# A change to a kernel

A Trainium2 kernel in Tile. Each change is traced through the code before it is run; then its result is given, and at the end why.

## The inputs

From the reference program:

~~~python
kernel_name = 'mk_prb_d1_jaxref_r8_d39e0a'
_drawn_inputs = setup_inputs
def setup_inputs(seed: int=0):
    np.random.seed(seed)
    _w = jnp.asarray
    def _L0_attn_setup():
        import jax, jax.numpy as jnp
        import numpy as np
        NUM_BUCKETS = 63
        def _rp_bucket(N):
            rel = jnp.arange(N)[None, :] - jnp.arange(N)[:, None]
            half = NUM_BUCKETS // 2
            return (jnp.clip(rel, -half, half) + half).astype(jnp.int32)
        key = jax.random.key(seed)
        ks = jax.random.split(key, 7)
        B, N, C, H = (4, 128, 128, 16)
        hd = C // H
        g = lambda k, shp, sc: jax.random.normal(k, shp, jnp.float32) * sc
        return {'x': g(ks[0], (B, N, C), 1.0), 'w_qkv': g(ks[1], (3 * C, C), C ** (-0.5)), 'w_proj': g(ks[2], (C, C), C ** (-0.5)), 'b_proj': jnp.zeros((C,), jnp.float32), 'rpe_q_table': g(ks[3], (H, hd, NUM_BUCKETS), 0.02), 'rpe_k_table': g(ks[4], (H, hd, NUM_BUCKETS), 0.02), 'rpe_v_table': g(ks[5], (H, NUM_BUCKETS, hd), 0.02)}
    _L0_attn_in = _L0_attn_setup()
    def _L0_ffn_setup():
        import jax, jax.numpy as jnp
        import numpy as np
        E = 64
        K = 6
        CAP = 64
        ROUTE_SCALE = 1.0
        key = jax.random.key(seed)
        ks = jax.random.split(key, 9)
        B, S, D, I = (2, 128, 128, 88)
        SI = 2 * I
        s = 0.02
        return {'x': jax.random.normal(ks[0], (B, S, D), jnp.float32), 'gate_w': jax.random.normal(ks[1], (E, D), jnp.float32) * s, 'gate_b': jnp.zeros((E,), jnp.float32), 'w1': jax.random.normal(ks[2], (E, I, D), jnp.float32) * s, 'w2': jax.random.normal(ks[3], (E, D, I), jnp.float32) * s, 'w3': jax.random.normal(ks[4], (E, I, D), jnp.float32) * s, 'ws1': jax.random.normal(ks[5], (SI, D), jnp.float32) * s, 'ws2': jax.random.normal(ks[6], (D, SI), jnp.float32) * s, 'ws3': jax.random.normal(ks[7], (SI, D), jnp.float32) * s}
    _L0_ffn_in = _L0_ffn_setup()
    _d = {'L0_attn_x': _L0_attn_in['x'], 'L0_attn_w_qkv': _L0_attn_in['w_qkv'], 'L0_attn_w_proj': _L0_attn_in['w_proj'], 'L0_attn_b_proj': _L0_attn_in['b_proj'], 'L0_attn_rpe_q_table': _L0_attn_in['rpe_q_table'], 'L0_attn_rpe_k_table': _L0_attn_in['rpe_k_table'], 'L0_attn_rpe_v_table': _L0_attn_in['rpe_v_table'], 'L0_ffn_gate_w': _L0_ffn_in['gate_w'], 'L0_ffn_gate_b': _L0_ffn_in['gate_b'], 'L0_ffn_w1': _L0_ffn_in['w1'], 'L0_ffn_w2': _L0_ffn_in['w2'], 'L0_ffn_w3': _L0_ffn_in['w3'], 'L0_ffn_ws1': _L0_ffn_in['ws1'], 'L0_ffn_ws2': _L0_ffn_in['ws2'], 'L0_ffn_ws3': _L0_ffn_in['ws3']}
    _x0 = _d['L0_attn_x']
    _d['L0_attn_x'] = jax.random.normal(jax.random.fold_in(jax.random.key(seed), 1), (4, 1024, 128), dtype=_x0.dtype)
    del _x0
    return _d
def setup_inputs(seed=0):
    import zlib
    import numpy as np
    out = dict(_drawn_inputs(seed))
    spreads = {'L0_attn_b_proj': (0.0, 0.367), 'L0_ffn_gate_b': (0.0, 0.8)}
    factors = {'L0_attn_rpe_q_table': 39.96,
     'L0_attn_rpe_k_table': 64.0,
     'L0_attn_rpe_v_table': 16.493,
     'L0_ffn_gate_w': 8.0,
     'L0_ffn_w1': 8.0,
     'L0_ffn_w2': 8.0,
     'L0_ffn_w3': 8.0,
     'L0_ffn_ws1': 8.0,
     'L0_ffn_ws2': 8.0,
     'L0_ffn_ws3': 8.0}
    for name, (base, spread) in spreads.items():
        noise = np.random.default_rng([zlib.crc32(name.encode()), seed]).standard_normal(out[name].shape)
        drawn = base * np.exp(spread * noise) if base else spread * noise
        out[name] = jnp.asarray(drawn.astype(out[name].dtype))
    for name, factor in factors.items():
        out[name] = (out[name] * factor).astype(out[name].dtype)
    return out
~~~

## The kernel

This version passes the check below. Parts that the changes do not touch are left out, as marked.

~~~python
from contextlib import ExitStack
import numpy as np
import concourse.bass as bass
import concourse.tile as tile
from concourse import mybir
from concourse._compat import with_exitstack
F32 = mybir.dt.float32
I32 = mybir.dt.int32
AF = mybir.ActivationFunctionType
ALU = mybir.AluOpType
AX = mybir.AxisListType
P = 128
B, N, C = 4, 1024, 128
T = B * N
H, HD = 16, 8
PAD = 32
NP = N + 2 * PAD
SCALE = HD ** -0.5
EXT = 191
NEG = -1.0e30
E, TOPK, CAP, FI, SI = 64, 6, 64, 88, 176
UNITS = 16
SLOTS = 32
@with_exitstack
def attention_moe_kernel(ctx: ExitStack, tc: tile.TileContext, ins: dict, out: bass.AP):
    nc = tc.nc
    pe, act, dve, pool = nc.tensor, nc.scalar, nc.vector, nc.gpsimd
    ctx.enter_context(tc.manual_schedule(engines={mybir.EngineType.PE}))
    def mm(o, lhsT, rhs, start, stop=True):
        pe.matmul(o, lhsT, rhs, start=start, stop=stop, skip_group_check=True)
    def flip(o, in_, start):
# ... lines 32 to 41 stand in the diff
        eng.dma_start(t, src)
        return t
    xacc = cp.tile([P, T // P, C], F32, name="xacc")
    x_t = ins["x"].rearrange("(n p) c -> p n c", p=P)
    for b in range(B):
        (nc.sync if b % 2 == 0 else nc.scalar).dma_start(xacc[:, 8 * b : 8 * b + 8, :], x_t[:, 8 * b : 8 * b + 8, :])
# ... lines 48 to 60 stand in the diff
    wv = load("w_v", nc.sync)
    wp = load("w_proj", nc.sync)
    rv_ul = cp.tile([P, 2, 4, 36], F32, name="rv_ul")
    nc.sync.dma_start(rv_ul.rearrange("p a g r -> p (a g r)"), ins["rv_ul"].partition_broadcast(P))
    b_proj = cp.tile([P, C], F32, name="b_proj")
# ... lines 66 to 79 stand in the diff
            selv = sel.rearrange("p (h r) -> p h r", r=32)
            for r, s in cols:
# ... lines 82 to 88 stand in the diff
    s_d = nc.dram_tensor("s_rows", (2, 4, N), F32).ap()
    r_d = nc.dram_tensor("r_rows", (2, 4, N), F32).ap()
    def rows_of(d, b):
        return d[N * b : N * b + N, :].rearrange("(n p) c -> p n c", p=P)
    xnT = cp.tile([P, B, NP], F32, name="xnT")
    pool.memset(xnT[:, :, 0:PAD], 0.0)
    pool.memset(xnT[:, :, PAD + N : NP], 0.0)
    def layer_norm(b):
        mv = wk.tile([P, 8, 2], F32, tag="mv", name=f"mv{b}")
        for t in range(8):
            st = wk.tile([P, 6], F32, tag="st", name=f"st{b}_{t}", bufs=4)
            dve.bn_stats(st, xacc[:, 8 * b + t, :])
            dve.bn_aggr(mv[:, t, :], st)
        rstd = wk.tile([P, 8], F32, tag="rstd", name=f"rstd{b}")
# ... lines 103 to 109 stand in the diff
            flip(px[:, t // 4, 128 * (t % 4) : 128 * (t % 4) + 128], xn, t % 4 == 0)
        xv = xacc[:, 8 * b : 8 * b + 8, :]
        pool.tensor_tensor(xv, xv, b_proj.unsqueeze(1).to_broadcast([P, 8, C]), ALU.add)
        nc.sync.dma_start(rows_of(xs_d, b)[:, :, 0:C], xr)
        act.copy(xnT[:, b, PAD : PAD + N], px.rearrange("p c i -> p (c i)"))
    gather_i = cp.tile([CAP, E], I32, name="gather_i")
    scatter_i = cp.tile([CAP, E], I32, name="scatter_i")
    def zero_rows():
        zero = wk.tile([P, 8, C], F32, tag="o", name="zero", bufs=2)
        pool.memset(zero, 0.0)
        nc.sync.dma_start(xs_d[T : T + 1, :], zero.rearrange("p n c -> p (n c)")[0:1, 0 : C + E])
        for b in range(B):
# ... lines 122 to 131 stand in the diff
        dve.tensor_tensor(sc, lg, red[:, 0].unsqueeze(2).to_broadcast([P, 8, E]), ALU.subtract)
        act.activation(sc, sc, AF.Exp)
        yield
        dve.tensor_reduce(red[:, 1], sc, axis=AX.X, op=ALU.add)
        dve.reciprocal(red[:, 1], red[:, 1])
        dve.tensor_tensor(sc, sc, red[:, 1].unsqueeze(2).to_broadcast([P, 8, E]), ALU.mult)
        nc.sync.dma_start(rows_of(xs_d, b)[:, :, C : C + E], sc)
        bi = rp.tile([P, 8, E], F32, tag="bi", name=f"bi{b}")
        mr = rp.tile([P, 8, E], F32, tag="mr", name=f"mr{b}")
        dve.tensor_tensor(bi, sc, gb.unsqueeze(1).to_broadcast([P, 8, E]), ALU.add)
        for k in range(TOPK):
            yield
            dve.reduce_max(red[:, 0], bi, axis=AX.X)
            dve.tensor_tensor(mr, bi, red[:, 0].unsqueeze(2).to_broadcast([P, 8, E]), ALU.is_equal)
            dve.tensor_tensor(mr, mr, back.unsqueeze(1).to_broadcast([P, 8, E]), ALU.mult)
# ... lines 147 to 153 left out
        pk = psum(f"pkey{b}")
        for t in range(8):
            mm(pk[kr, t // 4, 128 * (t % 4) : 128 * (t % 4) + 128], mr[:, t, :], ident, t % 4 == 0)
        act.copy(key[kr, N * (b % 2) : N * (b % 2) + N], pk[kr].rearrange("p c i -> p (c i)"))
        yield
    def slots(rp, key, slot_c):
        part = rp.tile([P, CAP], F32, name="part")
        both = rp.tile([E, 2, CAP], F32, name="both")
        first = rp.tile([E, CAP], F32, name="first")
        for k in range(CAP // 8):
            dve.max(part[:, 8 * k : 8 * k + 8], key)
            dve.match_replace(key, part[:, 8 * k : 8 * k + 8], key, 0.0)
            yield
        for k in range(2):
            nc.sync.dma_start(both[:, k, :], part[E * k : E * k + E, :])
        yield
        flat = both.rearrange("e k c -> e (k c)")
# ... lines 171 to 182 stand in the diff
        yield
    def routing_setup(rp):
        gw = load("gate_w", nc.sync, p=rp)
        gb = rp.tile([P, E], F32, name="gb")
        nc.sync.dma_start(gb, ins["gate_b"].partition_broadcast(P))
        back = rp.tile([P, E], F32, name="back")
        nc.sync.dma_start(back, ins["back"].partition_broadcast(P))
        tok_val = load("tok_val", nc.sync, p=rp)
        slot_c = load("slot_c", nc.sync, p=rp)
        key = rp.tile([P, T // 2], F32, name="key")
        return key, gw, gb, back, tok_val, slot_c
# ... lines 194 to 200 stand in the diff
    def load_experts(mp, q):
        es = slice(4 * q, 4 * q + 4)
        w1 = mp.tile([C, 4, FI], F32, tag="w1", name=f"w1_{q}")
        w3 = mp.tile([C, 4, FI], F32, tag="w3", name=f"w3_{q}")
        w2 = mp.tile([FI, 4, C], F32, tag="w2", name=f"w2_{q}")
        nc.sync.dma_start(w1, ins["w1"][:, es, :])
        nc.sync.dma_start(w3, ins["w3"][:, es, :])
        nc.sync.dma_start(w2, ins["w2"][:, es, :])
        xg = mp.tile([CAP, 4, C + E], F32, tag="xg", name=f"xg{q}")
        for e in range(4):
            pool.indirect_dma_start(
                out=xg[:, e, :], out_offset=None, in_=xs_d[:, :],
                in_offset=bass.IndirectOffsetOnAxis(ap=gather_i[:, 4 * q + e : 4 * q + e + 1], axis=0),
# ... lines 214 to 239 stand in the diff
                in_=yw[:, e, :], in_offset=None, compute_op=ALU.add,
            )
        yield
    def shared(mp, k):
        b, c = divmod(k, 2)
        xc = xnT[:, b, PAD + 512 * c : PAD + 512 * c + 512]
        zs = wk.tile([FI, 2, 512], F32, tag="zs", name=f"zs{k}", bufs=1)
        for f in range(2):
# ... lines 248 to 277 stand in the diff
        nc.sync.dma_start(wt, bass.AP(ins["rv_ext"].tensor, 4 * hg * EXT * HD, [[HD, P], [EXT * HD, 4], [1, 512]]))
        return wt
    one9 = cp.tile([P, 288], F32, name="one9")
    nc.scalar.dma_start(one9, ins["one9"].partition_broadcast(P))
    v0s = []
    for k in range(2):
        v0 = cp.tile([P, 2, 4, 32], F32, name=f"v0_{k}")
        pool.memset(v0, 0.0)
        v0s.append(v0)
    def project(u, U):
        hg, b = divmod(u, B)
# ... lines 289 to 310 stand in the diff
            mm(pv[:, t // 8, 36 * (t % 8) : 36 * (t % 8) + 36], xnT[:, b, 64 * t : 64 * t + 128], wvg, t % 8 == 0)
        for m in range(8):
            o = 288 + 36 * (m % 4)
            mm(pv[:, m // 4, o : o + 36], xnT[:, b, PAD + 128 * m : PAD + 128 * m + 128], wvg, False)
        vn = wk.tile([P, 16, 36], F32, tag="vn", name=f"vn{u}")
        vf = wk.tile([P, 2, 8, 36], F32, tag="vf", name=f"vf{u}")
        dve.tensor_tensor(vn.rearrange("p (c n) r -> p c (n r)", c=2), pv[:, :, 0:288],
                          one9.unsqueeze(1).to_broadcast([P, 2, 288]), ALU.add)
        v0 = v0s[u % 2]
        for a in range(2):
            far = pv[:, :, 288:432].rearrange("p c (n r) -> p c n r", r=36)
            rv = rv_ul[:, a, hg, :]
# ... lines 323 to 398 stand in the diff
            for e in range(2):
# ... lines 400 to 457 stand in the diff
        k0 = 128 * m
        first = m == 0
        for a, i0, i1 in ((0, 0, k0 + 64), (1, k0 + 64, N)):
            s, t = max(i0, lo), min(i1, hi)
            if s >= t:
                continue
            for p in range(2):
                for e, h in heads(p):
                    v = U.v0[:, a, h, :] if m == 0 else U.vf[:, a, m, 9 * h : 9 * h + 9]
                    w = 32 if m == 0 else 9
                    mm(U.acc[32 * h : 32 * h + w, s - lo : t - lo], v, et[p][:, e, s - lo : t - lo], first)
            first = False
    def near_exp(u, U, c):
        for p in range(2):
            mb = wk.tile([P, 2, 512], F32, tag="mb", name=f"mb{u}_{p}_{c}", bufs=1)
            d = m_d[u % 2]
            nc.sync.dma_start(mb, bass.AP(d.tensor, (u % 2) * 4 * N + 2 * p * N + 512 * c, [[0, P], [N, 2], [1, 512]]))
            nt = U.nt[p, c]
# ... lines 476 to 496 stand in the diff
        nc.sync.dma_start(s_d[k], o.rearrange("(h r) i -> h r i", r=32)[:, 8, :])
        rs = wk.tile([P, 32], F32, tag="rs", name=f"rs{u}")
# ... lines 499 to 512 stand in the diff
            mm(pp[:, t // 4, 128 * (t % 4) : 128 * (t % 4) + 128], o[:, 128 * t : 128 * t + 128], wp[:, hg, :], t % 4 == 0)
        xv = xacc[:, 8 * b : 8 * b + 8, :].rearrange("p n c -> p (n c)")
        dve.tensor_tensor(xv, xv, pp.rearrange("p c i -> p (c i)"), ALU.add)
        yield
    route_ctx = ExitStack()
    rp = route_ctx.enter_context(tc.tile_pool(name="route", bufs=1))
    layer_norm(0)
    routing = routing_setup(rp)
    units = [Unit() for _ in range(UNITS)]
    tabs, wts = {0: score_tables(0)}, {}
    mp = None
    loaded = {}
    def side(u):
        if u < 0:
            zero_rows()
            for b in range(1, B):
                layer_norm(b)
                yield
        elif u < 4:
            yield from route(u, rp, *routing)
            if u == 3:
                yield from slots(rp, routing[0], routing[5])
        k = u - 5
        if 3 < u < 12:
            for q in (2 * k + 2, 2 * k + 3):
                loaded[q] = load_experts(mp, q)
        if 0 <= k < 8:
            for q in (2 * k, 2 * k + 1):
                yield from experts(mp, q, *loaded.pop(q))
            yield from shared(mp, k)
    def woven(*lists):
        done, at = [0] * len(lists), [0] * len(lists)
        while True:
            left = [j for j in range(len(lists)) if at[j] < len(lists[j])]
            if not left:
                return
            j = min(left, key=lambda j: done[j])
            width, emit = lists[j][at[j]]
# ... lines 551 to 615 stand in the diff
            project(u + 2, units[u + 2])
            if (u + 2) % B == 0:
                tabs[(u + 2) // B] = score_tables((u + 2) // B)
        if V and (u + 1) % B == 0:
            wts[(u + 1) // B] = value_table((u + 1) // B)
    project(0, units[0])
    for u in range(-1, UNITS):
        period(u)
        if u == 3:
            route_ctx.close()
            mp = ctx.enter_context(tc.tile_pool(name="moe", bufs=2))
    for _ in finish(UNITS - 1, units[UNITS - 1]):
# ... lines 628 to 634 stand in the diff
def constants():
    f = np.float32
    p = np.arange(P)
    d = {"ident": np.eye(P, dtype=f)}
    h8, d8 = p // HD, p % HD
    sel = np.zeros((P, 512), f)
    sel[p, 32 * h8 + d8] = 1.0
# ... lines 642 to 662 stand in the diff
    d["slot_c"] = np.arange(CAP, dtype=f)[:, None]
    return d
def layouts(a):
    d = {}
    d["x"] = a["L0_attn_x"].reshape(T, C)
    w = a["L0_attn_w_qkv"]
    d["w_q"], d["w_k"] = w[0:C], w[C : 2 * C]
    d["w_v"] = np.pad(w[2 * C :].T.reshape(C, H, HD), ((0, 0), (0, 0), (0, 1))).reshape(C, H * 9)
    wp = a["L0_attn_w_proj"].T.reshape(4, 4, HD, C)
    d["w_proj"] = np.pad(wp, ((0, 0), (0, 0), (0, 24), (0, 0))).reshape(4, P, C).transpose(1, 0, 2)
    d["b_proj"] = a["L0_attn_b_proj"]
    rq, rk, rv = (a[f"L0_attn_rpe_{n}_table"] for n in "qkv")
    d["tab_ends"] = np.stack([rk[:, :, 0], rk[:, :, 62], rq[:, :, 0], rq[:, :, 62]], -1).reshape(P, 4)
    ext = (EXT - 63) // 2
# ... lines 677 to 701 left out
~~~

## The check

Each version is built for the chip and then run in the instruction-level simulator with its race detector on. The run must end, and the outputs must be finite and agree with the reference within bounds. A version can fail by a data race, a semaphore race, a deadlock, NaN or inf, wrong values, a read of memory that it has not written, or a refusal by the build. The simulator fills memory that was never written with NaN and refuses most reads of bytes that still belong to an earlier tile. Tile gives a tile its slot at its first write; tiles of one tag take their slots in the order in which the code first writes them, while other ready work may be reordered; a deadlock over slots is found when the kernel is built.

## Change 1, to the kernel above

~~~diff
--- before.py
+++ after.py
@@ -32,10 +32,13 @@
         pe.matmul(o, in_, ident, start=start, stop=True, is_transpose=True, skip_group_check=True)
     cp = ctx.enter_context(tc.tile_pool(name="const", bufs=1))
     wk = ctx.enter_context(tc.tile_pool(name="work", bufs=2))
-    ps = ctx.enter_context(tc.tile_pool(name="ps", bufs=3, space=bass.MemoryType.PSUM))
-    pacc = ctx.enter_context(tc.tile_pool(name="acc", bufs=2, space=bass.MemoryType.PSUM))
+    ps2 = ctx.enter_context(tc.tile_pool(name="ps2", bufs=2, space=bass.MemoryType.PSUM))
+    ps1 = ctx.enter_context(tc.tile_pool(name="ps1", bufs=3, space=bass.MemoryType.PSUM))
+    pacc = ctx.enter_context(tc.tile_pool(name="acc", bufs=1, space=bass.MemoryType.PSUM))
     def psum(name):
-        return ps.tile([P, 2, 512], F32, tag="ps", name=name)
+        return ps2.tile([P, 2, 512], F32, tag="ps2", name=name)
+    def bank(name):
+        return ps1.tile([P, 512], F32, tag="ps1", name=name)
     def load(name, eng, src=None, shape=None, p=None):
         src = ins[name] if src is None else src
         t = (p or cp).tile(list(src.shape) if shape is None else shape, F32, tag=name, name=name)
@@ -48,13 +51,10 @@
     ident = load("ident", nc.scalar)
     eps = cp.tile([P, 1], F32, name="eps")
     dve.memset(eps, 1e-5)
-    rep_sel = load("rep_sel", nc.scalar)
     mask_q = load("mask_q", nc.scalar)
     mask_k = load("mask_k", nc.scalar)
-    mask_s = load("mask_s", nc.scalar)
     s_sel = load("s_sel", nc.scalar)
     scl_u = load("scl_u", nc.scalar)
-    ck = load("ck", nc.scalar)
     pat_u = load("pat_u", nc.scalar)
     pat_l = load("pat_l", nc.scalar)
     pat_k = load("pat_k", nc.scalar)
@@ -66,14 +66,16 @@
     nc.sync.dma_start(b_proj, ins["b_proj"].partition_broadcast(P))
     wq = cp.tile([P, 512], F32, name="wq")
     wkk = cp.tile([P, 512], F32, name="wkk")
+    wqr = cp.tile([P, 512], F32, name="wqr")
+    wkr = cp.tile([P, 512], F32, name="wkr")
     with tc.tile_pool(name="setup", bufs=1) as sp:
         bm = load("head_mask", nc.sync, p=sp)
         tabs = load("tab_ends", nc.sync, p=sp)
         diff = sp.tile([P, 1], F32, name="diff")
         dve.tensor_sub(diff, tabs[:, 0:1], tabs[:, 1:2])
-        for name, w_sb, cols in (
-            ("q", wq, ((9, tabs[:, 1:2]), (11, diff))),
-            ("k", wkk, ((10, tabs[:, 2:3]), (12, tabs[:, 3:4]))),
+        for name, w_sb, w_rep, cols in (
+            ("q", wq, wqr, ((9, tabs[:, 1:2]), (11, diff))),
+            ("k", wkk, wkr, ((10, tabs[:, 2:3]), (12, tabs[:, 3:4]))),
         ):
             w_nat = load("w_" + name, nc.sync, p=sp)
             sel = load("sel_" + name, nc.scalar, p=sp)
@@ -82,7 +84,10 @@
                 dve.tensor_scalar(selv[:, :, r], bm, s, SCALE, ALU.mult, ALU.mult)
             pw = psum("p_w" + name)
             mm(pw[:, 0, :], w_nat, sel, True)
+            rep = load("rep_" + name, nc.scalar, p=sp)
+            mm(pw[:, 1, :], w_nat, rep, True)
             dve.tensor_copy(w_sb, pw[:, 0, :])
+            act.copy(w_rep, pw[:, 1, :])
     xs_d = nc.dram_tensor("xs_rows", (T + 1, C + E), F32).ap()
     y_d = nc.dram_tensor("y_rows", (T + CAP, C), F32).ap()
     m_d = nc.dram_tensor("m_rows", (2, 4, N), F32).ap()
@@ -103,7 +108,7 @@
         act.activation(rstd, mv[:, :, 1], AF.Sqrt, bias=eps)
         dve.reciprocal(rstd, rstd)
         px = psum(f"pxT{b}")
-        xr = wk.tile([P, 8, C], F32, tag="et", name=f"xr{b}", bufs=3)
+        xr = wk.tile([P, 8, C], F32, tag="et", name=f"xr{b}", bufs=4)
         for t in range(8):
             xn = xr[:, t, :]
             dve.tensor_scalar(xn, xacc[:, 8 * b + t, :], mv[:, t, 0:1], rstd[:, t : t + 1], ALU.subtract, ALU.mult)
@@ -122,10 +127,10 @@
             nc.sync.dma_start(rows_of(y_d, b), zero)
         nc.sync.dma_start(y_d[T : T + CAP, :], zero[0:CAP, 0, :])
     def route(b, rp, key, gw, gb, back, tok_val, slot_c):
-        pg = psum(f"pg{b}")
+        pg = bank(f"pg{b}")
         for t in range(8):
-            mm(pg[:, 0, E * t : E * t + E], xnT[:, b, PAD + 128 * t : PAD + 128 * t + 128], gw, t == 0)
-        lg = pg[:, 0, :].rearrange("p (t e) -> p t e", e=E)
+            mm(pg[:, E * t : E * t + E], xnT[:, b, PAD + 128 * t : PAD + 128 * t + 128], gw, t == 0)
+        lg = pg.rearrange("p (t e) -> p t e", e=E)
         sc = rp.tile([P, 8, E], F32, tag="sc", name=f"sc{b}")
         red = rp.tile([P, 2, 8], F32, tag="red", name=f"red{b}", bufs=2)
         dve.reduce_max(red[:, 0], lg, axis=AX.X)
@@ -171,12 +176,12 @@
         for k in range(CAP // 8):
             dve.max(first[:, 8 * k : 8 * k + 8], flat)
             dve.match_replace(flat, first[:, 8 * k : 8 * k + 8], flat, 0.0)
-        pf = psum("pfirst")
-        mm(pf[0:CAP, 0, 0:E], first, ident[0:E, 0:E], True)
+        pf = bank("pfirst")
+        mm(pf[0:CAP, 0:E], first, ident[0:E, 0:E], True)
         tok = rp.tile([CAP, E], F32, name="tok")
         miss = rp.tile([CAP, E], F32, name="miss")
-        dve.tensor_scalar(tok, pf[0:CAP, 0, 0:E], -1.0, float(T), ALU.mult, ALU.add)
-        dve.tensor_scalar(miss, pf[0:CAP, 0, 0:E], 0.0, slot_c, ALU.is_equal, ALU.mult)
+        dve.tensor_scalar(tok, pf[0:CAP, 0:E], -1.0, float(T), ALU.mult, ALU.add)
+        dve.tensor_scalar(miss, pf[0:CAP, 0:E], 0.0, slot_c, ALU.is_equal, ALU.mult)
         dve.tensor_copy(gather_i, tok)
         dve.tensor_tensor(miss, miss, tok, ALU.add)
         dve.tensor_copy(scatter_i, miss)
@@ -194,7 +199,7 @@
     ws1 = load("ws1", nc.sync)
     ws3 = load("ws3", nc.sync)
     ws2 = load("ws2", nc.sync)
-    def silu_mul(mp, o, h1, h3, shape, tag):
+    def silu_mul(o, h1, h3):
         act.activation(o, h1, AF.Tanh, scale=0.5)
         dve.scalar_tensor_tensor(o, o, 1.0, h1, ALU.add, ALU.mult)
         dve.scalar_tensor_tensor(o, o, 0.5, h3, ALU.mult, ALU.mult)
@@ -214,26 +219,26 @@
             )
         return w1, w3, w2, xg
     def experts(mp, q, w1, w3, w2, xg):
-        px = psum(f"pxg{q}")
+        px = bank(f"pxg{q}")
         for e in range(4):
-            mm(px[:, 0, CAP * e : CAP * e + CAP], xg[:, e, 0:C], ident[0:CAP, 0:CAP], e == 0)
+            mm(px[:, CAP * e : CAP * e + CAP], xg[:, e, 0:C], ident[0:CAP, 0:CAP], e == 0)
         xgT = mp.tile([C, 4 * CAP], F32, tag="xgT", name=f"xgT{q}", bufs=1)
-        dve.tensor_copy(xgT, px[:, 0, 0 : 4 * CAP])
-        yield
-        ph = psum(f"ph{q}")
+        dve.tensor_copy(xgT, px[:, 0 : 4 * CAP])
+        yield
+        ph = bank(f"ph{q}").rearrange("p (k x) -> p k x", k=2)
         for k, w in ((0, w1), (1, w3)):
             for e in range(4):
-                mm(ph[0:FI, k, CAP * e : CAP * e + CAP], w[:, e, :], xgT[:, CAP * e : CAP * e + CAP], e == 0)
+                mm(ph[0:FI, k, CAP * e : CAP * e + CAP], w[:, e, :], xgT[:, CAP * e : CAP * e + CAP], e == 0 and k == 0)
         hs = mp.tile([FI, 4 * CAP], F32, tag="hs", name=f"hs{q}", bufs=1)
-        silu_mul(mp, hs, ph[0:FI, 0, 0 : 4 * CAP], ph[0:FI, 1, 0 : 4 * CAP], None, None)
-        yield
-        py = psum(f"py{q}")
+        silu_mul(hs, ph[0:FI, 0, :], ph[0:FI, 1, :])
+        yield
+        py = bank(f"py{q}")
         yw = mp.tile([CAP, 4, C], F32, tag="yw", name=f"yw{q}", bufs=1)
         for e in range(4):
-            mm(py[0:CAP, 0, C * e : C * e + C], hs[:, CAP * e : CAP * e + CAP], w2[:, e, :], e == 0)
+            mm(py[0:CAP, C * e : C * e + C], hs[:, CAP * e : CAP * e + CAP], w2[:, e, :], e == 0)
         x = C + 4 * q
         for e in range(4):
-            dve.tensor_scalar_mul(yw[:, e, :], py[0:CAP, 0, C * e : C * e + C], xg[:, e, x + e : x + e + 1])
+            dve.tensor_scalar_mul(yw[:, e, :], py[0:CAP, C * e : C * e + C], xg[:, e, x + e : x + e + 1])
         for e in range(4):
             pool.indirect_dma_start(
                 out=y_d[:, :], out_offset=bass.IndirectOffsetOnAxis(ap=scatter_i[:, 4 * q + e : 4 * q + e + 1], axis=0),
@@ -248,30 +253,29 @@
             pz = psum(f"pz{k}_{f}")
             for j, w in enumerate((ws1, ws3)):
                 mm(pz[0:FI, j, :], w[:, FI * f : FI * f + FI], xc, True)
-            silu_mul(mp, zs[:, f, :], pz[0:FI, 0, :], pz[0:FI, 1, :], None, None)
+            silu_mul(zs[:, f, :], pz[0:FI, 0, :], pz[0:FI, 1, :])
             yield
-        po = psum(f"pzo{k}")
+        po = bank(f"pzo{k}")
         for t in range(4):
             for f in range(2):
-                mm(po[:, 0, C * t : C * t + C], zs[:, f, C * t : C * t + C], ws2[:, f, :], t == 0 and f == 0)
+                mm(po[:, C * t : C * t + C], zs[:, f, C * t : C * t + C], ws2[:, f, :], t == 0 and f == 0)
         xv = xacc[:, 8 * b + 4 * c : 8 * b + 4 * c + 4, :].rearrange("p n c -> p (n c)")
-        dve.tensor_tensor(xv, xv, po[:, 0, :], ALU.add)
+        dve.tensor_tensor(xv, xv, po, ALU.add)
         yield
     class Unit:
         pass
     def heads(p):
         return ((e, 2 * p + e) for e in range(2))
     def score_tables(hg):
-        t1 = wk.tile([P, 2, 184], F32, tag="t1", name=f"t1_{hg}", bufs=1)
-        t2 = wk.tile([P, 2, 184], F32, tag="t2", name=f"t2_{hg}", bufs=1)
+        t1 = wk.tile([P, 188], F32, tag="t1", name=f"t1_{hg}", bufs=1)
+        t2 = wk.tile([P, 188], F32, tag="t2", name=f"t2_{hg}", bufs=1)
         for t, src in ((t1, ins["rk_ext"]), (t2, ins["rq_ext"])):
-            for p in range(2):
-                for e in range(2):
-                    for r in range(8):
-                        nc.sync.dma_start(
-                            t[64 * e + 8 * r : 64 * e + 8 * r + 8, p, :],
-                            bass.AP(src.tensor, (4 * hg + 2 * p + e) * HD * EXT + r, [[EXT, HD], [1, 184]]),
-                        )
+            for h in range(4):
+                for r in range(4):
+                    nc.sync.dma_start(
+                        t[32 * h + 8 * r : 32 * h + 8 * r + 8, :],
+                        bass.AP(src.tensor, (4 * hg + h) * HD * EXT + r, [[EXT, HD], [1, 188]]),
+                    )
         return t1, t2
     def value_table(hg):
         wt = wk.tile([P, 4, 512], F32, tag="wt", name=f"wt_{hg}", bufs=1)
@@ -289,22 +293,27 @@
         qu = wk.tile([P, N], F32, tag="qu", name=f"qu{u}")
         ql = wk.tile([P, N], F32, tag="ql", name=f"ql{u}")
         kf = wk.tile([P, NP], F32, tag="kf", name=f"kf{u}")
-        kn = wk.tile([P, N], F32, tag="kn", name=f"kn{u}")
-        pool.memset(kf[:, 0:PAD], 0.0)
-        pool.memset(kf[:, PAD + N : NP], 0.0)
-        pq = psum(f"pq{u}")
-        for c in range(2):
-            mm(pq[:, c, :], wq[:, 128 * hg : 128 * hg + 128], xnT[:, b, PAD + 512 * c : PAD + 512 * c + 512], True)
-        by = lambda t: t.rearrange("p (n i) -> p n i", i=P)
-        pqv = pq.rearrange("p c (n i) -> p (c n) i", i=P)
-        dve.scalar_tensor_tensor(by(qu), pqv, scl_u, pat_u.unsqueeze(1).to_broadcast([P, 8, P]), ALU.mult, ALU.add)
-        dve.tensor_tensor(by(ql), pqv, pat_l.unsqueeze(1).to_broadcast([P, 8, P]), ALU.add)
-        pk = psum(f"pk{u}")
-        for c in range(2):
-            mm(pk[:, c, :], wkk[:, 128 * hg : 128 * hg + 128], xnT[:, b, PAD + 512 * c : PAD + 512 * c + 512], True)
-        act.activation(kf[:, PAD : PAD + N], pk.rearrange("p c i -> p (c i)"), AF.Identity, bias=ck)
-        pkv = pk.rearrange("p c (n i) -> p (c n) i", i=P)
-        dve.tensor_tensor(by(kn), pkv, pat_k.unsqueeze(1).to_broadcast([P, 8, P]), ALU.add)
+        qm = wk.tile([P, N], F32, tag="qm", name=f"qm{u}", bufs=1)
+        km = wk.tile([P, NP], F32, tag="km", name=f"km{u}", bufs=1)
+        for t in (kf, km):
+            pool.memset(t[:, 0:PAD], 0.0)
+            pool.memset(t[:, PAD + N : NP], 0.0)
+        def rows(name, w):
+            p = psum(f"{name}{u}")
+            for c in range(2):
+                mm(p[:, c, :], w[:, 128 * hg : 128 * hg + 128], xnT[:, b, PAD + 512 * c : PAD + 512 * c + 512], True)
+            return lambda x: p.rearrange("p c (n x) -> p (c n) x", x=x)
+        by = lambda t, x: t.rearrange("p (n x) -> p n x", x=x)
+        bc = lambda m, n, x: m.unsqueeze(2).to_broadcast([P, n, x])
+        pq = rows("pq", wq)
+        dve.scalar_tensor_tensor(by(qu, 64), pq(64), scl_u, bc(pat_u, 16, 64), ALU.mult, ALU.add)
+        dve.tensor_tensor(by(ql, 64), pq(64), bc(pat_l, 16, 64), ALU.add)
+        pk = rows("pk", wkk)
+        dve.tensor_tensor(by(kf[:, PAD : PAD + N], 32), pk(32), bc(pat_k, 32, 32), ALU.add)
+        pk = rows("prk", wkr)
+        dve.tensor_tensor(by(km[:, PAD : PAD + N], 4), pk(4), mask_k.unsqueeze(1).to_broadcast([P, 256, 4]), ALU.mult)
+        pq = rows("prq", wqr)
+        dve.tensor_tensor(by(qm, 4), pq(4), mask_q.unsqueeze(1).to_broadcast([P, 256, 4]), ALU.mult)
         pv = psum(f"pv{u}")
         wvg = wv[:, 36 * hg : 36 * hg + 36]
         for t in range(16):
@@ -323,76 +332,50 @@
             dve.tensor_tensor(vf[:, a].rearrange("p (c n) r -> p c n r", c=2), far,
                               rv.unsqueeze(1).unsqueeze(1).to_broadcast([P, 2, 4, 36]), ALU.add)
             pool.tensor_copy(v0[:, a, :, 0:9], vf[:, a, 0, :].rearrange("p (h r) -> p h r", r=9))
-        U.qu, U.ql, U.kf, U.kn, U.vn, U.vf, U.v0 = qu, ql, kf, kn, vn, vf, v0
+        U.qu, U.ql, U.kf, U.qm, U.km, U.vn, U.vf, U.v0 = qu, ql, kf, qm, km, vn, vf, v0
         U.mx = wk.tile([P, 3, 4, 8], F32, tag="mx", name=f"mx{u}")
         U.nt = {}
     def near_scores(u, U, tabs):
         t1, t2 = tabs
-        qm, km = [], []
-        pr = [psum(f"prq{u}_{p}") for p in range(2)]
+        kb = [wk.tile([P, 2, 8, P], F32, tag=f"kb{p}", name=f"kb{u}_{p}", bufs=1) for p in range(2)]
+        for gh in range(2):
+            pkb = [psum(f"pkb{u}_{p}_{gh}") for p in range(2)]
+            for g16 in range(16):
+                g = 16 * gh + g16
+                for par in range(2):
+                    for h in range(4):
+                        r = slice(32 * h, 32 * h + 32)
+                        kv = U.km[r, 64 * par : 64 * par + N].rearrange("p (n w) -> p n w", w=128)[:, :, 4 * g : 4 * g + 4]
+                        ov = pkb[h // 2][64 * par : 64 * par + 64, h % 2, :].rearrange("p (n w) -> p n w", w=64)
+                        mm(ov[:, :, 4 * g16 : 4 * g16 + 4], t2[r, 124 - 4 * g : 188 - 4 * g], kv, g16 == 0)
+            for p in range(2):
+                act.copy(kb[p][:, :, :, 64 * gh : 64 * gh + 64], pkb[p].rearrange("p e (n w) -> p e n w", w=64))
+            yield
+        tiles = lambda t, c: t[:, 512 * c : 512 * c + 512].rearrange("p (t i) -> p t i", i=64)
         for c in range(2):
+            pn = [psum(f"pn{u}_{p}_{c}") for p in range(2)]
+            for n4 in range(4):
+                for h in range(4):
+                    flip(pn[h // 2][:, h % 2, 128 * n4 : 128 * n4 + 128], kb[h // 2][:, h % 2, 4 * c + n4, :], n4 == 0)
+            for g in range(16):
+                for h in range(4):
+                    r = slice(32 * h, 32 * h + 32)
+                    mm(tiles(pn[h // 2][:, h % 2, :], 0)[:, :, 4 * g : 4 * g + 4], t1[r, 60 - 4 * g : 188 - 4 * g],
+                       tiles(U.qm[r, :], c)[:, :, 4 * g : 4 * g + 4], False)
+            for t in range(8):
+                i0 = 512 * c + 64 * t
+                for h in range(4):
+                    r = slice(32 * h, 32 * h + HD)
+                    mm(pn[h // 2][:, h % 2, 64 * t : 64 * t + 64], U.kf[r, i0 : i0 + 128], U.ql[r, i0 : i0 + 64], False)
             for p in range(2):
-                r = slice(64 * p, 64 * p + 64)
-                mm(pr[p][:, c, :], rep_sel[r, :], U.ql[r, 512 * c : 512 * c + 512], True)
-        for p in range(2):
-            t = wk.tile([P, N], F32, tag="qm", name=f"qm{u}_{p}")
-            dve.tensor_tensor(t.rearrange("p (n r) -> p n r", r=8), pr[p].rearrange("p c (n r) -> p (c n) r", r=8),
-                              mask_q.unsqueeze(1).to_broadcast([P, 128, 8]), ALU.mult)
-            qm.append(t)
-        yield
-        pr = [psum(f"prk{u}_{p}") for p in range(2)]
-        for c in range(2):
-            for p in range(2):
-                r = slice(64 * p, 64 * p + 64)
-                mm(pr[p][:, c, :], rep_sel[r, :], U.kf[r, PAD + 512 * c : PAD + 512 * c + 512], True)
-        for p in range(2):
-            t = wk.tile([P, NP], F32, tag="km", name=f"km{u}_{p}")
-            pool.memset(t[:, 0:PAD], 0.0)
-            pool.memset(t[:, PAD + N : NP], 0.0)
-            dve.tensor_tensor(t[:, PAD : PAD + N].rearrange("p (n r) -> p n r", r=8),
-                              pr[p].rearrange("p c (n r) -> p (c n) r", r=8),
-                              mask_k.unsqueeze(1).to_broadcast([P, 128, 8]), ALU.mult)
-            km.append(t)
-        yield
-        for p in range(2):
-            kb = wk.tile([P, 2, 8, P], F32, tag="kb", name=f"kb{u}_{p}", bufs=1)
-            for gh in range(2):
-                pkb = psum(f"pkb{u}_{p}_{gh}")
-                for g8 in range(8):
-                    g = 8 * gh + g8
-                    for e in range(2):
-                        r = slice(64 * e, 64 * e + 64)
-                        for par in range(2):
-                            kv = km[p][r, 64 * par : 64 * par + N].rearrange("p (n w) -> p n w", w=128)[:, :, 8 * g : 8 * g + 8]
-                            ov = pkb[64 * par : 64 * par + 64, e, :].rearrange("p (n w) -> p n w", w=64)[:, :, 8 * g8 : 8 * g8 + 8]
-                            mm(ov, t2[r, p, 120 - 8 * g : 184 - 8 * g], kv, g8 == 0)
-                act.copy(kb[:, :, :, 64 * gh : 64 * gh + 64], pkb.rearrange("p e (n w) -> p e n w", w=64))
-                yield
-            for c in range(2):
-                pn = psum(f"pn{u}_{p}_{c}")
-                for n4 in range(4):
-                    n = 4 * c + n4
-                    for e in range(2):
-                        flip(pn[:, e, 128 * n4 : 128 * n4 + 128], kb[:, e, n, :], n4 == 0)
-                for g in range(8):
-                    for e in range(2):
-                        r = slice(64 * e, 64 * e + 64)
-                        qv = qm[p][r, 512 * c : 512 * c + 512].rearrange("p (t i) -> p t i", i=64)[:, :, 8 * g : 8 * g + 8]
-                        ov = pn[:, e, :].rearrange("p (t i) -> p t i", i=64)[:, :, 8 * g : 8 * g + 8]
-                        mm(ov, t1[r, p, 56 - 8 * g : 184 - 8 * g], qv, False)
-                for t in range(8):
-                    i0 = 512 * c + 64 * t
-                    for e, h in heads(p):
-                        r = slice(32 * h, 32 * h + HD)
-                        mm(pn[:, e, 64 * t : 64 * t + 64], U.kf[r, i0 : i0 + 128], U.ql[r, i0 : i0 + 64], False)
                 nt = wk.tile([P, 2, 512], F32, tag="nt", name=f"nt{u}_{p}_{c}", bufs=6)
-                dve.tensor_copy(nt, pn)
+                (act.copy if p else dve.tensor_copy)(nt, pn[p])
                 if c == 0:
                     pool.memset(nt[0:32, :, 0:64], NEG)
                 else:
                     pool.memset(nt[96:128, :, 448:512], NEG)
                 U.nt[p, c] = nt
-                yield
+            yield
     def near_max(u, U, p, c):
         pt = psum(f"pt{u}_{p}_{c}")
         for n4 in range(4):
@@ -400,58 +383,55 @@
                 flip(pt[:, e, 128 * n4 : 128 * n4 + 128], U.nt[p, c][:, e, 128 * n4 : 128 * n4 + 128], True)
         dve.reduce_max(U.mx[:, 2, 2 * p : 2 * p + 2, 4 * c : 4 * c + 4],
                        pt.rearrange("p e (n w) -> p e n w", w=128), axis=AX.X)
-    def far_max(u, U, n, p, half):
-        base = 128 * n
-        a, z = max(0, base - 32), min(N, base + 160)
-        w = (64 + a + N - z) // 2
+    def far_max(u, U, n, p, half, wide):
+        base, w = 128 * n, (N - 64) // 2
         parts = []
-        for r0, lhs, k0, k1 in ((0, U.qu, base + 96, min(N, base + 160)), (64, U.ql, a, base + 32)):
-            for o in range(0, 64, k1 - k0):
-                parts.append((o, k1 - k0, r0, 64, lhs, k0))
-        for o, lhs, k0, k1 in ((64, U.ql, 0, a), (64 + a, U.qu, z, N)):
-            for lo, hi in ((0, w), (w, 2 * w)):
-                s, t = max(o, lo), min(o + k1 - k0, hi)
-                if s < t:
-                    parts.append((s, t - s, 0, 128, lhs, k0 + s - o))
-        parts = [x for x in parts if half * w <= x[0] < half * w + w]
-        p1 = psum(f"p1_{u}_{n}_{p}_{half}")
-        def emit(o, width, r0, rows, lhs, k0):
+        for o, lhs, k0, k1 in ((0, U.ql, 0, base + 32), (base + 32, U.qu, base + 96, N)):
+            s, t = max(o, half * w), min(o + k1 - k0, half * w + w)
+            if s < t:
+                parts.append((s - half * w, t - s, lhs, k0 + s - o))
+        name = f"p1_{u}_{n}_{p}_{half}"
+        both = psum(name) if wide else None
+        p1 = [both[:, e, :] if wide else bank(f"{name}_{e}") for e in range(2)]
+        def emit(o, width, lhs, k0):
             for e, h in heads(p):
                 r = slice(32 * h, 32 * h + 32)
-                mm(p1[r0 : r0 + rows, e, o : o + width], lhs[r, base + r0 : base + r0 + rows],
-                   U.kf[r, PAD + k0 : PAD + k0 + width], True)
+                mm(p1[e][:, o : o + width], lhs[r, base : base + 128], U.kf[r, PAD + k0 : PAD + k0 + width], True)
         def read():
-            dve.reduce_max(U.mx[:, half, 2 * p : 2 * p + 2, n], p1[:, :, 0:w], axis=AX.X)
-        return [(x[1], lambda x=x: emit(x[0] - half * w, *x[1:])) for x in parts], read
+            if wide:
+                dve.reduce_max(U.mx[:, half, 2 * p : 2 * p + 2, n], both[:, :, 0:w], axis=AX.X)
+                return
+            for e, h in heads(p):
+                dve.reduce_max(U.mx[:, half, h, n : n + 1], p1[e][:, 0:w], axis=AX.X)
+        return [(x[1], lambda x=x: emit(*x)) for x in parts], read
     def max_rows(u, U):
         ng = wk.tile([P, 32], F32, tag="ng", name=f"ng{u}")
         dve.tensor_reduce(ng, U.mx.rearrange("p k h n -> p (h n) k"), axis=AX.X, op=ALU.max, negate=True)
-        pm = psum(f"pm{u}")
-        mm(pm[0:32, 0, 0:128], ng, ident, True)
+        pm = bank(f"pm{u}")
+        mm(pm[0:32, 0:128], ng, ident, True)
         ms = wk.tile([32, P], F32, tag="ms", name=f"ms{u}")
-        act.copy(ms, pm[0:32, 0, 0:128])
+        act.copy(ms, pm[0:32, 0:128])
         d = m_d[u % 2]
         nc.sync.dma_start(d.rearrange("h (n i) -> (h n) i", i=P), ms)
         for q in (U.qu, U.ql):
             nc.sync.dma_start(q.rearrange("(h r) i -> h r i", r=32)[:, 8, :], d)
-    def far_exp(u, U, c, m, p):
+    def far_exp(u, U, c, m, p, slot):
         lo, hi = 512 * c, 512 * c + 512
         k0 = 128 * m
         parts = []
-        for q, k, i0, i1 in ((U.qu, U.kf[:, PAD:], 0, k0 - 64), (U.qu, U.kn, k0 - 64, k0 + 64),
-                             (U.ql, U.kn, k0 + 64, k0 + 192), (U.ql, U.kf[:, PAD:], k0 + 192, N)):
-            s, t = max(i0, lo, 0), min(i1, hi, N)
+        for q, i0, i1 in ((U.qu, 0, k0 + 64), (U.ql, k0 + 64, N)):
+            s, t = max(i0, lo), min(i1, hi)
             if s < t:
-                parts.append((s, t, q, k))
+                parts.append((s, t, q))
         p2 = psum(f"p2_{u}_{c}_{m}_{p}")
-        et = wk.tile([P, 2, 512], F32, tag="et", name=f"et{u}_{c}_{m}_{p}", bufs=3)
-        def emit(s, t, q, k):
+        et = wk.tile([P, 2, 512], F32, tag="et", name=f"et{u}_{c}_{m}_{p}", bufs=4)
+        def emit(s, t, q):
             for e, h in heads(p):
                 r = slice(32 * h, 32 * h + 32)
-                mm(p2[:, e, s - lo : t - lo], k[r, k0 : k0 + 128], q[r, s:t], True)
+                mm(p2[:, e, s - lo : t - lo], U.kf[r, PAD + k0 : PAD + k0 + 128], q[r, s:t], True)
         def read():
             act.activation(et, p2, AF.Exp)
-            U.et[p] = et
+            U.et[slot] = et
         return [(x[1] - x[0], lambda x=x: emit(*x)) for x in parts], read
     def far_values(u, U, c, m, et):
         lo, hi = 512 * c, 512 * c + 512
@@ -476,21 +456,20 @@
             pool.tensor_tensor(nt, nt, mb, ALU.add)
             act.activation(nt, nt, AF.Exp)
     def near_values(u, U, c, wt):
-        pS = psum(f"pS{u}_{c}")
+        pS = bank(f"pS{u}_{c}")
         for g in range(16):
             for h in range(4):
                 en = U.nt[h // 2, c][:, h % 2, :].rearrange("p (t i) -> p t i", i=64)[:, :, 4 * g : 4 * g + 4]
-                ov = pS[32 * h : 32 * h + 32, 0, :].rearrange("p (t i) -> p t i", i=64)[:, :, 4 * g : 4 * g + 4]
+                ov = pS[32 * h : 32 * h + 32, :].rearrange("p (t i) -> p t i", i=64)[:, :, 4 * g : 4 * g + 4]
                 mm(ov, wt[:, h, 480 - 32 * g : 512 - 32 * g], en, g == 0)
         sm = wk.tile([P, 512], F32, tag="sm", name=f"sm{u}_{c}", bufs=1)
-        dve.tensor_tensor(sm.rearrange("p (n r) -> p n r", r=4), pS[:, 0, :].rearrange("p (n r) -> p n r", r=4),
-                          mask_s.unsqueeze(1).to_broadcast([P, 128, 4]), ALU.mult)
+        dve.tensor_tensor(sm.rearrange("p (n r) -> p n r", r=4), pS.rearrange("p (n r) -> p n r", r=4),
+                          mask_q.unsqueeze(1).to_broadcast([P, 128, 4]), ALU.mult)
         for t in range(8):
             for h in range(4):
                 mm(U.acc[32 * h : 32 * h + 9, 64 * t : 64 * t + 64], U.vn[:, 8 * c + t, 9 * h : 9 * h + 9],
                    U.nt[h // 2, c][:, h % 2, 64 * t : 64 * t + 64], False)
         mm(U.acc, s_sel, sm, False)
-        act.copy(U.o[:, 512 * c : 512 * c + 512], U.acc)
     def finish(u, U):
         hg, b = divmod(u, B)
         o, k = U.o, u % 2
@@ -499,14 +478,12 @@
         flat = lambda d: d.rearrange("h (q x) -> (h q) x", x=32)
         nc.sync.dma_start(rs, flat(s_d[k]))
         yield
-        yield
         dve.reciprocal(rs, rs)
         nc.sync.dma_start(flat(r_d[k]), rs)
         rb = wk.tile([P, N], F32, tag="rb", name=f"rb{u}", bufs=1)
         nc.sync.dma_start(rb, bass.AP(r_d.tensor, k * 4 * N, [[N, 4], [0, 32], [1, N]]))
         yield
         pool.tensor_tensor(o, o, rb, ALU.mult)
-        yield
         yield
         pp = psum(f"pp{u}")
         for t in range(8):
@@ -551,65 +528,62 @@
             emit()
             done[j] += width
             at[j] += 1
-    def attention_steps(u):
-        if u > 0:
-            yield from finish(u - 1, units[u - 1])
-        if u + 1 < UNITS:
-            V = units[u + 1]
-            yield from near_scores(u + 1, V, tabs[(u + 1) // B])
-            for p in range(2):
-                for c in range(2):
-                    near_max(u + 1, V, p, c)
-                    yield
     def period(u):
         U = units[u] if u >= 0 else None
         V = units[u + 1] if u + 1 < UNITS else None
+        far = [(n, half, p) for n in range(8) for half in range(2) for p in range(2)]
+        done = finish(u - 1, units[u - 1]) if u > 0 else iter(())
+        near = near_scores(u + 1, V, tabs[(u + 1) // B]) if V else iter(())
+        other = side(u)
+        maxima = iter([(p, c) for c in range(2) for p in range(2)] if V else [])
+        plan = {0: "f", 2: "n", 3: "f", 5: "n", 7: "f", 9: "n", 11: "f", 13: "m", 15: "m", 20: "n", 24: "m", 26: "m"}
         if U:
-            U.acc, U.et = None, {}
+            U.et = {}
             U.o = wk.tile([P, N], F32, tag="o", name=f"o{u}", bufs=2)
-        streams = [list_steps for list_steps in (attention_steps(u), side(u))]
-        n_steps = [24, 14]
-        credit = [0.0, 0.0]
-        far = [(n, p, half) for n in range(8) for half in range(2) for p in range(2)]
-        ready = []
+        def values(j):
+            c, m = divmod(j, 8)
+            if m == 0:
+                U.acc = pacc.tile([P, 512], F32, tag="acc", name=f"acc{u}_{c}")
+            far_values(u, U, c, m, (U.et.pop(2 * j), U.et.pop(2 * j + 1)))
+        def leave(c):
+            act.copy(U.o[:, 512 * c : 512 * c + 512], U.acc)
         for k in range(SLOTS):
             lists, reads = [], []
             if U:
                 c, m, p = k // 16, (k // 2) % 8, k % 2
-                x, r = far_exp(u, U, c, m, p)
+                x, r = far_exp(u, U, c, m, p, k)
                 lists.append(x)
                 reads.append(r)
-            if V:
-                n, p, half = far[k]
-                x, r = far_max(u + 1, V, n, 1 - p, half)
-                lists.append(x)
-                reads.append(r)
+            if V and (U or k % 2 == 0):
+                for n, half, p in far[k : k + 1] if U else far[k : k + 2]:
+                    x, r = far_max(u + 1, V, n, 1 - p, half, not U and p == 0)
+                    lists.append(x)
+                    reads.append(r)
             woven(*lists)
             for r in reads:
                 r()
-            if U and k == 4:
-                near_exp(u, U, 0)
-            if U and k == 20:
-                near_exp(u, U, 1)
-            if U and k % 2 == 1:
-                ready.append((c, m, dict(U.et)))
-            if U and k % 2 == 0 and ready or (U and k == SLOTS - 1):
-                todo = ready if k == SLOTS - 1 else ready[:1]
-                for c_, m_, et in todo:
-                    if m_ == 0:
-                        U.acc = pacc.tile([P, 512], F32, tag="acc", name=f"acc{u}_{c_}")
-                    far_values(u, U, c_, m_, et)
-                    if m_ == 7:
-                        near_values(u, U, c_, wts[u // B])
-                ready = ready[len(todo):]
-            for j, s in enumerate(streams):
-                credit[j] += n_steps[j] / (SLOTS - 2)
-                while credit[j] >= 1:
-                    credit[j] -= 1
-                    next(s, None)
-        for s in streams:
-            for _ in s:
-                pass
+            if U:
+                if k in (4, 20):
+                    near_exp(u, U, k // 16)
+                if k % 2 == 1 and k > 2:
+                    values((k - 3) // 2)
+                if k == 17:
+                    near_values(u, U, 0, wts[u // B])
+                    leave(0)
+            step = plan.get(k)
+            if step is None:
+                next(other, None)
+            elif step == "m":
+                for p, c in [next(maxima, None)] if V else []:
+                    near_max(u + 1, V, p, c)
+            else:
+                next(done if step == "f" else near, None)
+        for _ in other:
+            pass
+        if U:
+            near_values(u, U, 1, wts[u // B])
+            values(15)
+            leave(1)
         if V:
             max_rows(u + 1, V)
         if u + 2 < UNITS:
@@ -628,7 +602,7 @@
         pass
     for b in range(B):
         xv = xacc[:, 8 * b : 8 * b + 8, :]
-        y = wk.tile([P, 8, C], F32, tag="et", name=f"y{b}", bufs=3)
+        y = wk.tile([P, 8, C], F32, tag="et", name=f"y{b}", bufs=4)
         nc.sync.dma_start(y, rows_of(y_d, b))
         pool.tensor_tensor(xv, xv, y, ALU.add)
         nc.sync.dma_start(rows_of(out, b), xv)
@@ -642,21 +616,20 @@
     d["sel_k"] = sel
     d["sel_q"] = sel * f(SCALE)
     d["head_mask"] = (h8[:, None] == np.arange(H)[None, :]).astype(f)
-    d["rep_sel"] = (((p[:, None] // 32) % 2 == p[None, :] // 64) & (p[:, None] % 32 == d8[None, :])).astype(f)
-    d["mask_q"] = (np.arange(8)[None, :] == 7 - (h8 % 8)[:, None]).astype(f)
+    rep = ((np.arange(512)[None, :] // 32 == h8[:, None]) & (np.arange(512)[None, :] % 8 == d8[:, None])).astype(f)
+    d["rep_k"] = rep
+    d["rep_q"] = rep * f(SCALE)
+    d["mask_q"] = (np.arange(4)[None, :] == 3 - (h8 % 4)[:, None]).astype(f)
     d["mask_k"] = d["mask_q"] * f(SCALE)
-    d["mask_s"] = (np.arange(4)[None, :] == 3 - (h8 % 4)[:, None]).astype(f)
     d["s_sel"] = ((p[:, None] // 32 == p[None, :] // 32) & (d8[:, None] == p[None, :] % 32)).astype(f)
     r = p % 32
     d["scl_u"] = (r != 11).astype(f)[:, None]
-    d["ck"] = np.isin(r, (8, 9, 11)).astype(f)[:, None]
-    i = np.arange(P)[None, :]
     r = r[:, None]
-    neg = f(NEG)
-    d["pat_u"] = ((r == 10) + neg * (((r == 13) & (i >= 64)) | ((r == 14) & (i < 64)))).astype(f)
-    d["pat_l"] = ((r == 12) + neg * (((r == 15) & (i >= 64)) | ((r == 16) & (i < 64)))).astype(f)
-    near = ((r == 13) & (i < 32)) | ((r == 14) & (i < 96)) | ((r == 15) & (i >= 32)) | ((r == 16) & (i >= 96))
-    d["pat_k"] = (np.isin(r, (8, 9, 11)) | near).astype(f)
+    tile_of = np.where(r - 13 == np.arange(16)[None, :], f(NEG), f(0.0))
+    d["pat_u"] = ((r == 10) + tile_of).astype(f)
+    d["pat_l"] = ((r == 12) + tile_of).astype(f)
+    o = np.arange(32)[None, :] - (2 * (r - 13) - 1)
+    d["pat_k"] = (np.isin(r, (8, 9, 11)) | ((r >= 13) & (r < 29) & (o >= 0) & (o < 4))).astype(f)
     d["tok_val"] = (T - (P * np.arange(T // P)[None, :] + p[:, None])).astype(f)
     d["one9"] = (np.arange(288) % 9 == 8).astype(f)
     d["back"] = E - np.arange(E, dtype=f)
~~~

### Trace

1. The diff in order.
- PSUM pools: `ps` (3×2 banks) and `acc` (2) become `ps2` (2×2), `ps1` (3×1) and `acc` (1).
- Constants: `rep_sel`, `mask_s`, `ck` go; `wqr`, `wkr` and setup loads `rep_q`, `rep_k` come.
- `et` goes to 4 buffers.
- `route`, `slots`, `experts`, `shared` use `bank`; `ph` packs two halves into one bank.
- `score_tables` becomes [P,188], with four shifts per head.
- `project`: `qm`, `km` (bufs 1) made here, `kn` gone, new patterns.
- `near_scores`: tags `kb0`, `kb1`, K=32 matmuls, four steps.
- `far_max`, `far_exp`: two parts instead of several.
- `near_values`, `finish`, `period`: new step plan.
- Host constants.

2. PSUM count: 2·2 + 3 + 1 = 8 banks, exactly the eight of the memory. `bank` is one [P,512] fp32 tile, 2 KiB. It fits.

3. SBUF in bytes per partition. Down: `kn` 8192, `qm` 4096, `km` 4352, tables 2·720, `rep_sel` 512, patterns about 1280. Up: second `kb` 8192, `et` 4096, `wqr` and `wkr` 4096. The net is negative. Setup gains 4096 in a pool closed early, and the route pool alone has an 8192-byte `key`. No growth matters.

4. Does `ph` lose its second half? Start is `e == 0 and k == 0`. The first matmul clears the written bits of the bank on quadrants 0 to 2 (88 rows). The k=1 matmuls find clear bits at columns 256 to 511 and overwrite. With the old per-k start nothing already complete would be added to either. Reads of both halves see written data.

5. Setup: `mm(pw[:, 1, :], w_nat, rep, True)` goes to a bank other than `pw[:, 0, :]`. `rep[p, col]` selects col//32 = head and col%8 = d, so each head gets four copies of its 8 channels. `rep_q` carries SCALE as `sel_q` does; `rep_k` is plain and `mask_k` carries SCALE, as before.

6. Table indices. Row 32h+8r+d holds ext[j+r]; r=3 with 188 columns ends at 191 = EXT, in bounds. `mask_q` keeps i%4 = 3−r. With i = 4g+3−r, `t1[r, 60 - 4*g ...]` gives 60−4g+k+r = 63−i+k; the old 56−8g+k+r with i = 8g+7−r gives the same 63−i+k. For `t2`, 124−4g+j+r = 127−key+j, again as before. For `t1`, g=15 gives 0:128; for `t2`, g=31 gives 0:64, g=0 gives 124:188. The key view at par=1 ends at 64+1024 = 1088 = NP.

7. Could the K=32 matmuls of different row tiles meet in one bank? The Trainium skill's PSUM page says different row tiles must not write one bank at once. In `pkb[h // 2][..., h % 2, :]` each h owns its bank, and par changes only the column half, partitions 0–63 or 64–127. In `pn` the matmuls for h also stay in bank h, after the K=128 flips. `far_max` and `far_exp` give each e its bank. No two distinct 32-row tiles share one while a tile is live.

8. Written bits in `pkb`: start at `g16 == 0` per (h, par) clears that bank on its own two quadrants. Later groups write other columns and overwrite. In `pn` the first flip has start, the others follow, then t1 and kf add without start. All 512 columns were written by flips first.

9. New masks. `pat_k` row 13+t is 1 on 32-blocks 2t−1..2t+2, keys 64t−32 to 64t+96. `pat_u` and `pat_l` row 13+t is −1e30 on query tile t. That is the near window `U.kf[r, i0 : i0 + 128]` minus the pad. Rows 8, 9, 11 of `kf` are 1, as `ck` gave. Shapes: `bc(pat_u, 16, 64)` against 2·8 tiles; `bc(pat_k, 32, 32)`; masks [P,256,4]. All match.

10. `far_exp` for m=3: k0=384. Tile 6 (384–447) is qu, near 352–479, so what is left is above. Tile 7 (448–511) is ql, near 416–543, so what is left is below. Tile 5 is qu, near to 415, rest above. The split at k0+64 equals that in `far_values`. Columns cover 512 for either c.

11. `far_max`: lengths base+32 and 928−base sum to 960, w=480. n=7: keys 0–927 and 992–1023, halves 480 and 448+32. The skipped base+32..base+95 is near for both tiles. Two starts in one bank leave data intact since nothing accumulates. All of `mx[:, 0:2]` is filled: 32 entries by `far[k:k+1]`, or pairs at even k when u=−1; an odd k there calls `woven()` with nothing and it returns.

12. Does the four-slot `et` block? At k=3 tiles 0–3 exist; `values(0)` reads 0 and 1 before k=4 writes. k=5: `values(1)`. k=31: `values(14)`, then `values(15)` after the loop. Keys 2j, 2j+1 equal slot k = 16c+2m+p. No wait runs backwards.

13. `acc` has one slot. `values(7)` at k=17, then `near_values(0)` and `leave(0)`; `values(8)` first writes at k=19, after the copy in program order. For c=1, near additions precede `values(15)` but follow the start in `values(8)`. The order of a sum is free here.

14. `nt` has six slots. In period u the steps of `near_scores` are k=2, 5, 9, 20. k=9 adds two to U's four: six. k=20 needs U's c=0 pair, last read by `near_values` at k=17. `near_max` runs at 13 and 15 for c=0, 24 and 26 for c=1, after their tiles.

15. PSUM slots on the manually ordered tensor engine: `pkb` and `pn` take both `ps2` slots, but no other `psum` write lies between their first write and their copies. `far_max` takes two of three banks and is read in the same k. Side-work banks are read before another request depends on them.

16. Single-buffer tiles: `project(u+2)` rewrites `qm`, `km` after `near_scores(u+1)` ended at k=20. `kb` is last read by those flips. `t1`, `t2` are replaced at the end of period 2, after unit 3's scores; `wt` at the end of period 3, after unit 3's `near_values`. `finish` now has four steps, k=0, 3, 7, 11, all before `o` of the next unit is first written at k=17.

17. Engine legality: the DVE operations take one PSUM input each (`pq`, `pk`, `h1`, `h3`, `po`), and patterns are in SBUF. GpSimd touches only `km`, `kf`, `nt`, `v0`, `o`, never PSUM. `near_values` uses `mask_q`, whose new value equals the old `mask_s`.

18. Weighing: no fault was found. The riskiest new access is the c=1 `nt` write at k=20, which needs slots freed by `near_values(u, U, 0, ...)` under `if k == 17`; that line closes it. The next riskiest, the shared-bank `ph`, is closed by its single start. The forecast is that the version passes; the remaining doubt is in the left-out lines and in unseen builder behaviour.

Verdict before the run: it passes the check (chance of passing: 86 in 100).

### Result

The version passed the check. It also gave the right result on a Trainium2 chip.

## Why change 1 passed

A near version deadlocked:

~~~text
DeadlockException: Deadlock detected!
Tile km1_1254 (needed by I-1257, InstMemset from kernel.py::299) is waiting for a slot of tag 'km' of pool 'work' (bufs=1); all of that tag's slots are held by km0_261.
Tile kf2_2670 (needed by I-2673, InstMemset from kernel.py::299) is waiting for a slot of tag 'kf' of pool 'work' (bufs=2); all of that tag's slots are held by kf0_259, kf1_1252.
Tile p1_0_0_0_0_1_319 (needed by I-323, InstMatmult from kernel.py::30) is waiting for a slot of tag 'ps1' of pool 'ps1' (bufs=3); all of that tag's slots are held by p1_0_0_0_0_0_318, p1_0_0_1_0_0_316, p1_0_0_1_0_1_317.
[cut]
~~~

From that version to this one:

~~~diff
--- before.py
+++ after.py
@@ -384,5 +384,5 @@
         dve.reduce_max(U.mx[:, 2, 2 * p : 2 * p + 2, 4 * c : 4 * c + 4],
                        pt.rearrange("p e (n w) -> p e n w", w=128), axis=AX.X)
-    def far_max(u, U, n, p, half):
+    def far_max(u, U, n, p, half, wide):
         base, w = 128 * n, (N - 64) // 2
         parts = []
@@ -391,5 +391,7 @@
             if s < t:
                 parts.append((s - half * w, t - s, lhs, k0 + s - o))
-        p1 = [bank(f"p1_{u}_{n}_{p}_{half}_{e}") for e in range(2)]
+        name = f"p1_{u}_{n}_{p}_{half}"
+        both = psum(name) if wide else None
+        p1 = [both[:, e, :] if wide else bank(f"{name}_{e}") for e in range(2)]
         def emit(o, width, lhs, k0):
             for e, h in heads(p):
@@ -397,4 +399,7 @@
                 mm(p1[e][:, o : o + width], lhs[r, base : base + 128], U.kf[r, PAD + k0 : PAD + k0 + width], True)
         def read():
+            if wide:
+                dve.reduce_max(U.mx[:, half, 2 * p : 2 * p + 2, n], both[:, :, 0:w], axis=AX.X)
+                return
             for e, h in heads(p):
                 dve.reduce_max(U.mx[:, half, h, n : n + 1], p1[e][:, 0:w], axis=AX.X)
@@ -552,5 +557,5 @@
             if V and (U or k % 2 == 0):
                 for n, half, p in far[k : k + 1] if U else far[k : k + 2]:
-                    x, r = far_max(u + 1, V, n, 1 - p, half)
+                    x, r = far_max(u + 1, V, n, 1 - p, half, not U and p == 0)
                     lists.append(x)
                     reads.append(r)
~~~

The place most easily broken is period −1. There `U` is None, so `far[k : k + 2]` makes two `far_max` calls at each even k, woven together and read only after `woven(*lists)`. Each narrow call needs two `bank` tiles, four in all, against the three slots of tag `ps1`.

The near version did that. At k=0 the first call is p=1 (`1 - p`) and the second p=0. For n=0, half=0 each list has widths 32 and 448, so `woven` emits the first part of p=1, the first part of p=0, then the rest. The message shows this: `ps1` is held by `p1_0_0_1_0_0`, `p1_0_0_1_0_1` and `p1_0_0_0_0_0`, while `p1_0_0_0_0_1` waits. The second part of p=1 stands behind that matmul in the manual order of the tensor engine, so its `reduce_max` cannot free a bank. The waits on `km` and `kf` are likely consequences.

`not U and p == 0` makes the first call of each pair wide: `both = psum(name) if wide else None` takes one two-bank slot of `ps2`, and only the other call takes two of the three `ps1` slots. For u ≥ 0 there is at most one call per k, two banks. The rule is from the code (`bufs=3`, manual order) and the message.

The trace in hindsight. The forecast was right, but the deciding place was not counted. Step 11 noted "pairs at even k when u=−1" without adding up the pair's banks, and no step mentions `wide`.

Step 15 says "`far_max` takes two of three banks": false for a wide call, which takes no `ps1` bank and one `ps2` slot. That is what keeps the pair at two `ps1` banks instead of four.

Step 17 says "GpSimd touches only `km`, `kf`, `nt`, `v0`, `o`": false. Printed pool operations also touch `xacc`, `b_proj`, `xnT`, `vf`, `mb`, `rb` and `zero`, all in SBUF.

Step 18 ranks the `nt` write at k=20 as riskiest; its slot count holds. The result settles the doubt it left over unseen lines and the builder, for this version.

To carry over. When a PSUM pool is split into smaller tags under a manual tensor-engine order, count for each special period, here u = −1, how many tiles of each tag the woven matmuls open before the first read that can free one.
